# Filler matmuls on the tensor engine at the chunk ends of attention and in the routing tail before the expert loop

A Trainium2 kernel in raw Bass, reviewed for correctness before it was run.

## The reference

~~~python
import numpy as np
import jax
import jax.numpy as jnp
def _softmax(x, axis=-1):
    return jax.nn.softmax(x, axis=axis)
def _gelu(x):
    return jax.nn.gelu(x, approximate=True)
def _silu(x):
    return jax.nn.silu(x)
def _sigmoid(x):
    return jax.nn.sigmoid(x)
def _layernorm(x, axis=-1, eps=1e-05):
    m = jnp.mean(x, axis=axis, keepdims=True)
    v = jnp.var(x, axis=axis, keepdims=True)
    return (x - m) / jnp.sqrt(v + eps)
def _scatter_add(tgt, idx, src, axis=0):
    return tgt.at[idx].add(src)
def _segment_sum(src, seg, n):
    return jax.ops.segment_sum(src, seg, n)
kernel_name = 'mk_sandwich_d1_jaxref_r8_bd52fb'
def setup_inputs(seed: int=0):
    np.random.seed(seed)
    _w = jnp.asarray
    def _L0_attn_setup():
        import jax, jax.numpy as jnp
        import numpy as np
        B, S, E, H = (2, 256, 256, 16)
        NOPE, ROPE, VD = (128, 64, 128)
        QH = NOPE + ROPE
        LORA = 64
        ROPE_THETA = 10000.0
        EPS = 1e-06
        def _rope(xp, cos, sin):
            d2 = xp.shape[-1] // 2
            x1, x2 = (xp[..., :d2], xp[..., d2:])
            return jnp.concatenate([x1 * cos - x2 * sin, x2 * cos + x1 * sin], axis=-1)
        key = jax.random.key(seed)
        ks = jax.random.split(key, 5)
        sd = lambda n: 1.0 / np.sqrt(n)
        return {'x': jax.random.normal(ks[0], (B, S, E), jnp.float32), 'wq': jax.random.normal(ks[1], (E, H * QH), jnp.float32) * sd(E), 'wkv_a': jax.random.normal(ks[2], (E, LORA + ROPE), jnp.float32) * sd(E), 'wkv_b': jax.random.normal(ks[3], (LORA, H * (NOPE + VD)), jnp.float32) * sd(LORA), 'wo': jax.random.normal(ks[4], (H * VD, E), jnp.float32) * sd(H * VD), 'kv_norm_scale': jnp.ones((LORA,), jnp.float32)}
    _L0_attn_in = _L0_attn_setup()
    def _L0_ffn_setup():
        import jax, jax.numpy as jnp
        import numpy as np
        B, S, H = (1, 128, 256)
        F = 128
        E = 16
        K = 2
        NS = 1
        ROUTE_SCALE = 1.0
        key = jax.random.key(seed)
        ks = jax.random.split(key, 8)
        def w(k, shape, fan_in):
            return jax.random.normal(k, shape, jnp.float32) * fan_in ** (-0.5)
        return {'hidden_states': jax.random.normal(ks[0], (B, S, H), jnp.float32), 'gate_w': w(ks[1], (H, E), H), 'expert_bias': jnp.zeros((E,), jnp.float32), 'shared_gate_w': w(ks[2], (H, F * NS), H), 'shared_up_w': w(ks[3], (H, F * NS), H), 'shared_down_w': w(ks[4], (F * NS, H), F * NS), 'experts_gate_up': w(ks[5], (E, H, 2 * F), H), 'experts_down': w(ks[6], (E, F, H), F)}
    _L0_ffn_in = _L0_ffn_setup()
    _d = {'L0_attn_x': _L0_attn_in['x'], 'L0_attn_wq': _L0_attn_in['wq'], 'L0_attn_wkv_a': _L0_attn_in['wkv_a'], 'L0_attn_wkv_b': _L0_attn_in['wkv_b'], 'L0_attn_wo': _L0_attn_in['wo'], 'L0_attn_kv_norm_scale': _L0_attn_in['kv_norm_scale'], 'L0_ffn_gate_w': _L0_ffn_in['gate_w'], 'L0_ffn_expert_bias': _L0_ffn_in['expert_bias'], 'L0_ffn_shared_gate_w': _L0_ffn_in['shared_gate_w'], 'L0_ffn_shared_up_w': _L0_ffn_in['shared_up_w'], 'L0_ffn_shared_down_w': _L0_ffn_in['shared_down_w'], 'L0_ffn_experts_gate_up': _L0_ffn_in['experts_gate_up'], 'L0_ffn_experts_down': _L0_ffn_in['experts_down']}
    _x0 = _d['L0_attn_x']
    _d['L0_attn_x'] = jax.random.normal(jax.random.fold_in(jax.random.key(seed), 1), (1, 2048, 256), dtype=_x0.dtype)
    del _x0
    return _d
def reference(L0_attn_x, L0_attn_wq, L0_attn_wkv_a, L0_attn_wkv_b, L0_attn_wo, L0_attn_kv_norm_scale, L0_ffn_gate_w, L0_ffn_expert_bias, L0_ffn_shared_gate_w, L0_ffn_shared_up_w, L0_ffn_shared_down_w, L0_ffn_experts_gate_up, L0_ffn_experts_down):
    def _L0_attn_ref(x, wq, wkv_a, wkv_b, wo, kv_norm_scale):
        import jax, jax.numpy as jnp
        import numpy as np
        B, S, E, H = (2, 256, 256, 16)
        NOPE, ROPE, VD = (128, 64, 128)
        QH = NOPE + ROPE
        LORA = 64
        ROPE_THETA = 10000.0
        EPS = 1e-06
        def _rope(xp, cos, sin):
            d2 = xp.shape[-1] // 2
            x1, x2 = (xp[..., :d2], xp[..., d2:])
            return jnp.concatenate([x1 * cos - x2 * sin, x2 * cos + x1 * sin], axis=-1)
        b, s, _ = x.shape
        q = (x @ wq).reshape(b, s, H, QH).transpose(0, 2, 1, 3)
        q_nope, q_pe = (q[..., :NOPE], q[..., NOPE:])
        kva = x @ wkv_a
        ckv, k_pe = (kva[..., :LORA], kva[..., LORA:])
        ckv = ckv * jax.lax.rsqrt(jnp.mean(ckv * ckv, axis=-1, keepdims=True) + EPS)
        ckv = ckv * kv_norm_scale
        kv = (ckv @ wkv_b).reshape(b, s, H, NOPE + VD).transpose(0, 2, 1, 3)
        k_nope, v = (kv[..., :NOPE], kv[..., NOPE:])
        pos = jnp.arange(s, dtype=jnp.float32)
        inv = 1.0 / ROPE_THETA ** (jnp.arange(0, ROPE, 2, dtype=jnp.float32) / ROPE)
        ang = pos[:, None] * inv
        cos, sin = (jnp.cos(ang), jnp.sin(ang))
        q_pe = _rope(q_pe, cos, sin)
        k_pe = _rope(k_pe[:, None, :, :], cos, sin)
        qs = jnp.concatenate([q_nope, q_pe], axis=-1)
        ks_ = jnp.concatenate([k_nope, jnp.broadcast_to(k_pe, (b, H, s, ROPE))], axis=-1)
        scale = QH ** (-0.5)
        scores = jnp.einsum('bhqd,bhkd->bhqk', qs, ks_) * scale
        causal = jnp.tril(jnp.ones((s, s), dtype=bool))
        scores = jnp.where(causal, scores, jnp.finfo(scores.dtype).min)
        attn = jax.nn.softmax(scores, axis=-1)
        out = jnp.einsum('bhqk,bhkd->bhqd', attn, v)
        out = out.transpose(0, 2, 1, 3).reshape(b, s, H * VD)
        return out @ wo
    def _L0_ffn_ref(hidden_states, gate_w, expert_bias, shared_gate_w, shared_up_w, shared_down_w, experts_gate_up, experts_down):
        import jax, jax.numpy as jnp
        import numpy as np
        B, S, H = (1, 128, 256)
        F = 128
        E = 16
        K = 2
        NS = 1
        ROUTE_SCALE = 1.0
        b, s, h = hidden_states.shape
        x = hidden_states.reshape(-1, h)
        T = x.shape[0]
        router_logits = (x @ gate_w).astype(jnp.float32)
        scores = jax.nn.sigmoid(router_logits)
        _, selected = jax.lax.top_k(scores + expert_bias[None, :], K)
        top_scores = jnp.take_along_axis(scores, selected, axis=1)
        top_scores = top_scores / (top_scores.sum(-1, keepdims=True) + 1e-20)
        top_scores = top_scores * ROUTE_SCALE
        shared = jax.nn.silu(x @ shared_gate_w) * (x @ shared_up_w) @ shared_down_w
        comb = jnp.zeros((T, E), jnp.float32).at[jnp.arange(T)[:, None], selected].add(top_scores)
        routed = jnp.zeros_like(x)
        for e in range(E):
            gu = x @ experts_gate_up[e]
            g, u = jnp.split(gu, 2, axis=-1)
            routed = routed + comb[:, e:e + 1] * (jax.nn.silu(g) * u @ experts_down[e])
        return (shared + routed).reshape(b, s, h)
    x = L0_attn_x
    x = x + _layernorm(_L0_attn_ref(_layernorm(x, axis=-1), L0_attn_wq, L0_attn_wkv_a, L0_attn_wkv_b, L0_attn_wo, L0_attn_kv_norm_scale), axis=-1)
    x = x + _layernorm(_L0_ffn_ref(_layernorm(x, axis=-1), L0_ffn_gate_w, L0_ffn_expert_bias, L0_ffn_shared_gate_w, L0_ffn_shared_up_w, L0_ffn_shared_down_w, L0_ffn_experts_gate_up, L0_ffn_experts_down), axis=-1)
    return x
_drawn_inputs = setup_inputs
def setup_inputs(seed=0):
    import zlib
    import numpy as np
    out = dict(_drawn_inputs(seed))
    spreads = {'L0_attn_kv_norm_scale': (1.0, 0.2), 'L0_ffn_expert_bias': (0.0, 0.1)}
    factors = {}
    for name, (base, spread) in spreads.items():
        noise = np.random.default_rng([zlib.crc32(name.encode()), seed]).standard_normal(out[name].shape)
        drawn = base * np.exp(spread * noise) if base else spread * noise
        out[name] = jnp.asarray(drawn.astype(out[name].dtype))
    for name, factor in factors.items():
        out[name] = (out[name] * factor).astype(out[name].dtype)
    return out
~~~

## The kernel before

This version passed the check below.

Parts that the change does not touch are left out, as marked.

~~~python
from contextlib import ExitStack
import concourse.bass as bass
from concourse import mybir
F32 = mybir.dt.float32
F16 = mybir.dt.float16
BF16 = mybir.dt.bfloat16
U32 = mybir.dt.uint32
ALU = mybir.AluOpType
ACT = mybir.ActivationFunctionType
AX = mybir.AxisListType
P = 128
S, E = 2048, 256
NT = S // P
KE = E // P
H, NOPE, ROPE, VD, LORA = 16, 128, 64, 128, 64
QH = NOPE + ROPE
DK = LORA + ROPE
NP = H // 2
CQ = 512
NC = S // CQ
TC = CQ // P
HG = 4
NG = H // HG
QB = 4 * NG
NE, F = 16, 128
NX = NE + 1
TOPK = 2
MT = (TOPK * S + NE * (P - 1)) // P + 1
GT = NT + MT
XR = 4
SM_SCALE = float(QH) ** -0.5
LN_EPS, RMS_EPS = 1e-5, 1e-6
WS = 64.0
RAW = KE * 2 * F + E
LAG = 2
ST_RING, MX_RING, P_RING = 2, 2, 4
KT_AFTER, PE_AFTER = 7, 12
TURN_UNITS = [1, 2, 1, 0, 0, 1, 1, 1, 2, 1, 0, 0]
NEG = -1e30
ROOTS = 2 + (NT - TC) // 2
OUT_PARTS = [(g, j, j + TC // 2) for g in range(NC) for j in (0, TC // 2)]
C_ID, C_COS, C_SIN = 0, P, P + NT * ROPE // 2
C_SEL = C_SIN + NT * ROPE
C_BLK = C_SEL + 32
C_IOTA = C_BLK
C_TOK = C_IOTA + NE
C_ROW = C_TOK + NT
C_TILE = C_ROW + 2
C_END = C_TILE + MT
C_TAB = C_END
def attention_moe(nc, x, wq, wkv_a, wkv_b, wo, kv_scale, gate_w, bias, sh_gate, sh_up, sh_down,
                  ex_gu, ex_down, c32_d, c16_d, out):
    with ExitStack() as ctx:
        def sb(name, shape, dt=F32):
            return ctx.enter_context(nc.sbuf_tensor(name, shape, dt))
        def sem(name):
            return ctx.enter_context(nc.semaphore(name))
        c32 = sb("c32", [P, C_END])
        c16 = sb("c16", [P, 7 * P + H], BF16)
        kvs = sb("kvs", [P, LORA])
        biasb = sb("biasb", [P, NE])
# ... lines 62 to 65 left out
        WO = sb("WO", [P, NP, E])
# ... lines 67 to 102 left out
        A = sb("A", [P, 8192])
        B = sb("B", [P, 4096])
        C = sb("C", [P, 4096])
        D = sb("D", [P, 4096])
# ... lines 107 to 112 left out
        QT_A = A[:, :].bitcast(F16).rearrange("p (h w q) -> p h w q", h=H, w=2)
        QT_W = [w[:, :, :].rearrange("p a b -> p (a b)")[:, 0:8 * 2 * CQ].rearrange("p (h w q) -> p h w q", h=8, w=2)
# ... lines 115 to 141 left out
        OT = C[:, :]
# ... lines 143 to 157 left out
        tile_id = c32[:, C_TILE:C_END]
        identb, mask_qk, mask_kq, negident, zerob, before, onesb = (c16[:, i * P:(i + 1) * P] for i in range(7))
        of_head = c16[:, 7 * P:]
        xn2_d = nc.dram_tensor("xn2_rows", (S, E), F32, kind="Internal").ap()
        x1_d = nc.dram_tensor("x1_rows", (S, E), F32, kind="Internal").ap()
        res_d = nc.dram_tensor("results", (GT * P, E), F32, kind="Internal").ap()
        map_d = nc.dram_tensor("token_map", (NE * S, 1), F32, kind="Internal").ap()
        ps = ctx.enter_context(nc.psum_tensor("ps", [P, 8, 512], F32))
        BK_X, BK_O, BK_M = 4, 6, 7
# ... lines 167 to 209 left out
        CR_EXP, CR_PV, CR_SUM, CR_MX, CR_L, CR_O, CR = ST_RING, P_RING, P_RING, MX_RING, 2, 1, 2
# ... lines 211 to 235 left out
        HR = ROPE // 2
# ... lines 237 to 285 left out
        def _(sp):
# ... lines 287 to 296 left out
            sp.dma_start(map_d.rearrange("(p b c) o -> p b (c o)", p=P, c=P // 2),
                         zerob.bitcast(F32).unsqueeze(1).broadcast_to([P, NE * S // P // (P // 2), P // 2])
                         ).then_inc(map_zero, 16)
            sp.wait_ge(kfin_ready, 1)
# ... lines 301 to 345 left out
            for qc in range(NC):
# ... lines 347 to 355 left out
                for p in range(NP):
# ... lines 357 to 361 left out
                    if Q_IN_LOOP(qc):
                        G = (qc + 1) * NG + p // 2
# ... lines 364 to 416 left out
        def _(pool):
            def add_up(qc, p, half):
                KT = tiles_of(qc)
# ... lines 420 to 484 left out
        def _(act):
# ... lines 486 to 490 left out
            act.dma_start(c32[:, P:], c32_d[:, P:C_END]).then_inc(in_const, 16)
            act.dma_start(c16[:, :], c16_d.bitcast(BF16)).then_inc(in_const, 16)
            for a in range(2):
                hs = slice(a * H // 2, (a + 1) * H // 2)
# ... lines 495 to 574 left out
            def scores_to_probs(qc, p):
                KT = tiles_of(qc)
                n0 = first_kt(qc) + p * KT
                cuts = (KT // 2, KT - 5)
                G = (qc + 1) * NG + p // 2
# ... lines 580 to 730 left out
        def _(dve):
# ... lines 732 to 736 left out
            V = nc.vector
# ... lines 738 to 872 left out
            def maxima(qc, p, j):
                U = units(qc)
# ... lines 875 to 891 left out
            def pair(qc, p):
                KT = tiles_of(qc)
                nq, np_ = (qc, p + 1) if p < NP - 1 else (qc + 1, 0)
                ahead = nq < NC
                G = (qc + 1) * NG + p // 2
# ... lines 897 to 923 left out
            def part_sums(qc, p):
                dve.wait_ge(sum_done, CR_SUM + first_kt(qc) + (p + 1) * tiles_of(qc))
                V.tensor_reduce(Lp[:, bass.ds(2 * p, 2), :],
                                Pacc[:, p % 2].rearrange("p s (b c) -> p s b c", c=32),
                                AX.X, ALU.add, apply_transpose=True).then_inc(l_done, 1)
            def cut_expert(p, r):
                e = 2 * p + r
# ... lines 931 to 1133 left out
                V.tensor_tensor(scr[:, 320:336], end, n_tiles, ALU.subtract)
                link(V.tensor_scalar(scr[:, 336:352], iota, -float(S), float(NT * P), ALU.mult, ALU.add))
                link(V.scalar_tensor_tensor(out=scr[:, 352:368], in0=scr[:, 320:336], scalar=float(P),
                                            in1=scr[:, 336:352], op0=ALU.mult, op1=ALU.add))
                shift = scr[:, 1792:1792 + TOPK * NT * NE].rearrange("p (k t e) -> p k t e", k=TOPK, t=NT)
                for k in range(TOPK):
                    ins = V.tensor_tensor(shift[:, k], pick[:, k], scr[:, 352:368].unsqueeze(1).broadcast_to([P, NT, NE]),
                                          ALU.mult)
                link(ins)
                moved = scr[:, 1700:1700 + NT * TOPK].rearrange("p (t k) -> p t k", k=TOPK)
                for k in range(TOPK):
                    ins = V.tensor_reduce(moved[:, :, k], shift[:, k], AX.X, ALU.add)
                link(ins)
                V.tensor_tensor(res_i[:, :, :], moved, where[:, :, :], ALU.add).then_inc(res_ready, 1)
            def x_low(n, r):
                dve.wait_ge(exh_done, n + 1)
                V.tensor_tensor(xgl[:, r], ps[:, r, 0:E].rearrange("p (k c) -> p k c", k=KE), xgh[:, r],
                                ALU.subtract).then_inc(exl_done, 1)
            def product(n, r):
                dve.wait_ge(silu_done, n + 1)
                dve.wait_ge(ht_ready, n + 1)
                V.scalar_tensor_tensor(out=hx[:, r], in0=ps[:, 2 + r, F:2 * F], scalar=1 / WS, in1=sg[:, r],
                                       op0=ALU.mult, op1=ALU.mult).then_inc(h_ready, 1)
            def h_low(n, r):
                dve.wait_ge(hh_done, n + 1)
                V.tensor_tensor(hl[:, r], ps[:, 4 + r, 0:P], hh[:, r], ALU.subtract).then_inc(hl_done, 1)
            def step(n, r, k=None):
                if k is None or k < GT:
                    x_low(n, r % 2)
                if k is None or 0 <= k - 1 < GT:
                    product(n - 1, (r - 1) % 2)
                if k is None or 0 <= k - 2 < GT:
                    h_low(n - 2, r % 2)
            for k in range(XR):
                step(k, k, k)
                if k > 0:
                    (list_ends, list_of_tile, list_columns)[k - 1]()
            with dve.Fori(1, NT // XR - 1) as a:
                for r in range(XR):
                    step(XR * a + r, r)
            dve.wait_ge(tok_done, 1)
            V.tensor_copy(tok_i[:, :], ps[:, 0, E:E + MT]).then_inc(tok_ready, 1)
            with dve.Fori(NT // XR - 1, NT // XR + 3) as a:
                for r in range(XR):
                    step(XR * a + r, r)
            shares(NC - 1, 0)
            shares(NC - 1, 1)
            with dve.Fori(NT // XR + 3, NT // XR + 7) as a:
                for r in range(XR):
                    step(XR * a + r, r)
            result_rows()
            with dve.Fori(NT // XR + 7, GT // XR) as a:
                for r in range(XR):
                    step(XR * a + r, r)
            for k in range(GT, GT + 2):
                step(k, k % XR, k)
            def weighted(g, first, n):
                acc = parts_of(g, 0)
                for k in range(TOPK):
                    for j in range(first, n):
                        ins = V.scalar_tensor_tensor(out=acc[:, j], in0=parts_of(g, 2 + k)[:, j],
                                                     scalar=share[:, g * TC + j, k:k + 1], in1=acc[:, j],
                                                     op0=ALU.mult, op1=ALU.add)
                    link(ins)
                t0, t1 = g * TC + first, g * TC + n
                for t in range(t0, t1):
                    ins = V.bn_stats(st6[:, t, :], acc[:, t - g * TC])
                link(ins)
                for t in range(t0, t1):
                    ins = V.bn_aggr(mv[:, t, :], st6[:, t, :])
                link(ins)
                inv_std(t1, LN_EPS, src=mv[:, t0:t1, 1], first=t0)
                V.scalar_tensor_tensor(out=shiftb[:, t0:t1], in0=mv[:, t0:t1, 0], scalar=-1.0, in1=rstd[:, t0:t1],
                                       op0=ALU.mult, op1=ALU.mult).then_inc(shift_ready, 1)
            def residual(k, g, first, n):
                dve.wait_ge(normed, k + 1)
                acc = parts_of(g, 0)
                V.tensor_tensor(acc[:, first:n], acc[:, first:n], parts_of(g, 1)[:, first:n],
                                ALU.add).then_inc(out_ready, 1)
            for k, (g, first, n) in enumerate(OUT_PARTS):
                if first == 0:
                    dve.wait_ge(own_in[g], 32)
                dve.wait_ge(got_in[k], 16 * (n - first) * TOPK)
                weighted(g, first, n)
                if k:
                    residual(k - 1, *OUT_PARTS[k - 1])
            residual(len(OUT_PARTS) - 1, *OUT_PARTS[-1])
        @block.tensor
        def _(pe):
            T = nc.tensor
            def three(dst, ah, al, bh, bl, first=True, last=True):
                T.matmul(dst, ah, bh, start=first, stop=False)
                T.matmul(dst, ah, bl, start=False, stop=False)
                return T.matmul(dst, al, bh, start=False, stop=last)
            pe.wait_ge(in_ident, 16)
            pe.wait_ge(small_lo, 1)
            for t in range(NT + 1):
                if t < NT:
                    pe.wait_ge(xn_ready, t + 1)
                    if t >= 2:
                        pe.wait_ge(xl_done, t - 1)
                    for k in range(KE):
                        ins = T.transpose(ps[:, t % 2, k * P:(k + 1) * P], xn[:, t % 2, k * P:(k + 1) * P], ident)
                    ins.then_inc(xt_ready, 1)
                if t > 0:
                    u = t - 1
                    pe.wait_ge(xl_done, u + 1)
                    if u >= 2:
                        pe.wait_ge(kva_done, u - 1)
                    for k in range(KE):
                        tok = slice(u * P, (u + 1) * P)
                        ins = three(ps[:, 2 + u % 2, 0:DK], xnTh[:, k, tok], xnTl[:, k, tok],
                                    wsmh[:, k, 0:DK], wsml[:, k, 0:DK], k == 0, k == KE - 1)
                    ins.then_inc(kva_ready, 1)
            for h in range(H + 1):
                if h in (0, H // 2):
                    a = 2 * h // H
                    pe.wait_ge(in_wq[a], 16 * KE)
                    pe.wait_ge(in_wkvb[a], 16)
                    pe.wait_ge(in_wo[a], 16)
                if h < H:
                    if h >= 2:
                        pe.wait_ge(wt_done, h - 1)
                    b = 4 + h % 2
                    for k in range(KE):
                        T.transpose(ps[:, b, k * P:(k + 1) * P], wq_raw[:, k, h, 0:NOPE], ident)
                    for v in range(2):
                        ins = T.transpose(ps[:, b, 256 + v * LORA:256 + (v + 1) * LORA],
                                          wkvb_raw[0:LORA, h, v * NOPE:(v + 1) * NOPE], ident[0:LORA, 0:LORA])
                    ins.then_inc(wt_ready, 1)
                if h > 0:
                    g = h - 1
                    pe.wait_ge(wt_done, g + 1)
                    if g >= 2:
                        pe.wait_ge(wfl_done, g - 1)
                    b, w, o = 6 + g % 2, wT[:, g % 2, :], LORA * (g % 2)
                    for k in range(KE):
                        T.matmul(ps[:, b, k * LORA:(k + 1) * LORA], w[:, k * P:(k + 1) * P],
                                 w[:, 256:256 + LORA], start=True, stop=True)
                    T.matmul(ps[o:o + LORA, b, 128:384], w[:, 256 + LORA:384], wo_raw[:, g, :],
                             start=True, stop=True).then_inc(wf_ready, 1)
                    if g == KT_AFTER:
                        pe.wait_ge(kfin_ready, 1)
                        for t in range(NT):
                            ins = T.transpose(ps[:, t // TC, t % TC * P:(t % TC + 1) * P], kv[:, t, :], ident)
                            if t % TC == TC - 1:
                                ins.then_inc(kt_ready, 1)
            def turn_xn2(qc, k, bank):
                pe.wait_ge(xn2_ready, (qc + 1) * TC)
                src = ysb3 if qc == NC - 1 else yb
                for j in range(TC):
                    ins = T.transpose(ps[:, bank, j * P:(j + 1) * P], src[:, j, k * P:(k + 1) * P], ident)
                ins.then_inc(xt2_ready, 1)
            def logits(qc, bank):
                pe.wait_ge(x2l_done, (qc + 1) * KE)
                for j in range(TC):
                    for k in range(KE):
                        tok = slice(j * P, (j + 1) * P)
                        ins = three(ps[:, bank, j * NE:(j + 1) * NE], xn2_of(qc, 0)[:, k, tok], xn2_of(qc, 1)[:, k, tok],
                                    wsmh[:, k, DK:], wsml[:, k, DK:], k == 0, k == KE - 1)
                ins.then_inc(log_ready, 1)
            def ranks(qc, bank):
                pe.wait_ge(pickb_ready, qc + 1)
                pk = pickb[:, :, :].rearrange("p t e -> p (t e)")
                T.matmul(ps[:, bank, 64:64 + TC * NE], before, pk, start=True, stop=True)
                T.matmul(ps[:, bank, 64 + TC * NE:64 + 2 * TC * NE], onesb, pk, start=True,
                         stop=True).then_inc(rank_ready, 1)
            def project(G, b, bank):
                tok = slice(G // NG * CQ, (G // NG + 1) * CQ)
                cols = slice((G % NG * 4 + b) * P, (G % NG * 4 + b + 1) * P)
                for k in range(KE):
                    ins = three(ps[:, bank, :], WQh[:, k, cols], WQl[:, k, cols], xnTh[:, k, tok], xnTl[:, k, tok],
                                k == 0, k == KE - 1)
                ins.then_inc(qb_ready, 1)
            def project_half(G, i):
                tok = slice(G // NG * CQ + i * CQ // 2, G // NG * CQ + (i + 1) * CQ // 2)
                for x in range(2):
                    cols = slice((G % NG * 4 + 2 + x) * P, (G % NG * 4 + 3 + x) * P)
                    for k in range(KE):
                        ins = three(ps[:, BK_M, x * CQ // 2:(x + 1) * CQ // 2], WQh[:, k, cols], WQl[:, k, cols],
                                    xnTh[:, k, tok], xnTl[:, k, tok], k == 0, k == KE - 1)
                ins.then_inc(qb_ready, 1)
            def group_in(G):
                pe.wait_ge(lat_lo, 2 * G + 2)
                for i in range(4):
                    pe.wait_ge(*moved(G, i))
            def prime(r):
                for b in (2 * r, 2 * r + 1):
                    ins = T.matmul(ps[:, b, :], zerob, c16[:, 0:CQ], start=True, stop=True)
                ins.then_inc(primed, 1)
            def max_unit(qc, p, j):
                U = units(qc)
                if j == 0 and p % 2 == 0:
                    group_in(qc * NG + p // 2)
                s, i4, kc = j // (U // 2), j % (U // 2) // (qc + 1), j % (qc + 1)
                w = CQ if kc < qc else P * (i4 + 1)
                b = BK_X + j % MX_RING
                pe.wait_ge(mx_free, first_unit(qc) + p * U + j + 1)
                ins = T.matmul(ps[:, b, 0:w], qt(qc, 2 * p + s, 0)[:, i4 * P:(i4 + 1) * P],
                               KTh[:, kc * CQ:kc * CQ + w], start=True, stop=(kc < qc))
                if kc == qc:
                    ins = T.matmul(ps[:, b, w - P:w], identb, mask_qk, start=False, stop=True)
                ins.then_inc(mx_ready, 1)
            def spread(qc, p, s):
                k = 2 * (qc * NP + p) + s
                pe.wait_ge(m_ready, k + 1)
                for j in range(TC):
                    ins = T.matmul(ps[:, spread_bank(qc, p, s), j * P:(j + 1) * P],
                                   mrow[:, s, j:j + 1].broadcast_to([P, P]),
                                   negident, start=True, stop=True)
                ins.then_inc(wide_ready, 1)
            def scores(qc, p, kt, s):
                j = kt - TC * qc
                c0 = max(j, 0) * P
                keys = slice(kt * P, (kt + 1) * P)
                bk = 2 * (kt % ST_RING) + s
                qh, ql = (qt(qc, 2 * p + s, w)[:, c0:] for w in range(2))
                by_head = qc == kt == 0 and p
                if by_head and s == 0:
                    pe.wait_ge(head_seeded, p)
                if s == int(bool(by_head)):
                    pe.wait_ge(seeded, first_kt(qc) + p * tiles_of(qc) + kt + 1)
                for k, v in ((KTh, qh), (KTh, ql), (KTl, qh)):
                    ins = T.matmul(ps[:, bk, c0:], k[:, keys], v, start=False, stop=True, skip_group_check=True)
                if j >= 0:
                    ins = T.matmul(ps[:, bk, c0:c0 + P], identb, mask_kq, start=False, stop=True,
                                   skip_group_check=True)
                if s:
                    ins.then_inc(st_ready, 1)
            def values(qc, p, kt):
                KT = tiles_of(qc)
                c0 = max(kt - TC * qc, 0) * P
                if kt == 0:
                    pe.wait_ge(o_free, qc * NP + p + 1)
                    if qc == p == 0:
                        pe.wait_ge(wide_done, 2)
                    if qc and p == 0:
                        pe.wait_ge(z_ready, qc * TC)
                pe.wait_ge(exp_done, CR_EXP + first_kt(qc) + p * KT + kt + 1)
                for s in range(2):
                    ins = T.matmul(ps[LORA * s:LORA * (s + 1), BK_O, c0:], kv[:, kt, 0:LORA],
                                   Pr[:, kt % P_RING, s, c0:], start=(kt == 0), stop=(kt == KT - 1))
                ins.then_inc(pv_done, 1)
            def pair(qc, p):
                KT = tiles_of(qc)
                nq, np_ = (qc, p + 1) if p < NP - 1 else (qc + 1, 0)
                spreads = spread_slots(qc, p)
                G = (qc + 1) * NG + p // 2
                def between(slot):
                    if nq < NC and slot < 3 * KT:
                        for j in range(units_by(slot, qc, p), units_by(slot + 1, qc, p)):
                            max_unit(nq, np_, j)
                    if nq < NC and slot in spreads:
                        s = spreads.index(slot)
                        if s == 0 and Q_IN_LOOP(qc):
                            pe.wait_ge(rot_lo if p % 2 else lat_lo, 2 * G + 2)
                        elif s == 0 and qc == NC - 1 and p in (3, 4):
                            pe.wait_ge(x2l_done, (qc - 1) * KE + p - 2)
                        elif s == 0 and qc == NC - 1 and p == 5:
                            pe.wait_ge(log_out, qc)
                        else:
                            pe.wait_ge(wide_done, 2 * (nq * NP + np_) + s)
                        spread(nq, np_, s)
                    if Q_IN_LOOP(qc) and slot in (1, 8):
                        if slot == 8:
                            pe.wait_ge(rot_lo if p % 2 else lat_lo, 2 * G + 1)
                        elif p in (3, 4):
                            pe.wait_ge(x2l_done, (qc - 1) * KE + p - 2)
                        elif p == 5:
                            pe.wait_ge(log_out, qc)
                        elif p:
                            pe.wait_ge(wide_done, 2 * (qc * NP + p) + 2)
                        if p % 2:
                            project_half(G, slot // 8)
                        else:
                            project(G, slot // 8, BK_M)
                    if qc and 2 <= p <= 4 and slot == late(qc):
                        pe.wait_ge(wide_done, 2 * (nq * NP + np_) + 2)
                        if p <= 3:
                            turn_xn2(qc - 1, p - 2, BK_M)
                        if p == 4:
                            logits(qc - 1, BK_M)
                for kt in range(KT):
                    scores(qc, p, kt, 0)
                    between(3 * kt)
                    scores(qc, p, kt, 1)
                    between(3 * kt + 1)
                    if kt >= LAG:
                        values(qc, p, kt - LAG)
                    elif p:
                        values(qc, p - 1, KT - LAG + kt)
                    between(3 * kt + 2)
                between(3 * KT)
            pe.wait_ge(kl_done, NT // TC)
            pe.wait_ge(pe_lo, 4)
            pe.wait_ge(wfl_done, H)
            pe.wait_ge(in_const, 32)
            for G in range(2 * NG):
                for b in range(4):
                    if G:
                        pe.wait_ge(lat_lo if b < 2 else x_free, 2 * (G - 1) + b % 2 + 1)
                    project(G, b, b)
                    if b == 0 and G == 2 * NG - 1:
                        for s in range(2):
                            spread(0, 0, s)
                for j in first_units(G):
                    max_unit(0, 0, j)
            pe.wait_ge(lat_lo, 4 * NG)
            prime(0)
            pe.wait_ge(x_free, 4 * NG)
            prime(1)
            for qc in range(NC):
                KT = tiles_of(qc)
                for p in range(NP):
                    pair(qc, p)
                for kt in range(KT - LAG, KT):
                    values(qc, NP - 1, kt)
                def inv_spread(n):
                    if n >= 2:
                        pe.wait_ge(on_ready, qc * NP + n - 1)
                    for s in range(2):
                        h = 2 * n + s
                        ins = T.matmul(ps[LORA * s:LORA * (s + 1), inv_bank(n), :],
                                       of_head[0:3 * H, h:h + 1].broadcast_to([3 * H, LORA]), inv_rows[0:3 * H, :],
                                       start=True, stop=True)
                    ins.then_inc(spread_ready, 1)
                def out_product(j, n):
                    pe.wait_ge(on_ready, qc * NP + n + 1)
                    o = n * CQ + j * P
                    ins = T.matmul(ps[:, y_bank(j), 0:E], OT[:, o:o + P], WO[:, n, :],
                                   start=(n == 0), stop=(n == NP - 1))
                    if n == NP - 1:
                        ins.then_inc(mo_ready, 1)
                if qc < NC - 1:
                    prime(0)
                pe.wait_ge(l_done, CR_L + (qc + 1) * NP)
                pe.wait_ge(wide_done, min(2 * (qc + 1) * NP + 2, 2 * NC * NP))
                parts = Lp[:, :, :].rearrange("p h (j b) -> p h j b", b=4)
                for b in range(4):
                    ins = T.matmul(ps[32 * b:32 * b + 32, BK_M, 0:H * TC], quads, parts[:, :, :, b],
                                   start=True, stop=True)
                ins.then_inc(den_ready, 1)
                pe.wait_ge(o_free, CR_O + (qc + 1) * NP)
                pe.wait_ge(terms_ready, qc + 1)
                for j in range(TC):
                    ins = T.matmul(ps[0:3 * H, BK_O, j * P:(j + 1) * P],
                                   inv_terms[:, j, :, :].rearrange("p w h -> p (w h)"), identb,
                                   start=True, stop=True)
                ins.then_inc(turned_ready, 1)
                pe.wait_ge(inv_ready, qc + 1)
                pe.wait_ge(mx_free, CR_MX + (first_unit(qc + 1) + units(qc + 1) if qc < NC - 1 else first_unit(NC)))
                inv_spread(0)
                for n in range(NP):
                    if n + 1 < NP:
                        inv_spread(n + 1)
                    out_product(0, n)
                if qc:
                    ranks(qc - 1, 3)
                for j in range(1, TC):
                    for n in range(NP):
                        out_product(j, n)
                    if j == 1 and qc < NC - 1:
                        if qc:
                            pe.wait_ge(rank_read, qc)
                        prime(1)
                if qc < NC - 1:
                    pe.wait_ge(z_ready, qc * TC + 3)
            for k in range(KE):
                turn_xn2(NC - 1, k, 4 + k)
            logits(NC - 1, 6)
            ranks(NC - 1, 6)
            def turn_x(n, r, a, gathered):
                if gathered:
                    pe.wait_ge(xg_in[r], 16 * (a + 1 - NT // XR))
                else:
                    pe.wait_ge(row_in[r], 16 * (a + 1))
                pe.wait_ge(exl_done, n + 1)
                for k in range(KE):
                    ins = T.transpose(ps[:, r % 2, k * P:(k + 1) * P], xg[:, r, k * P:(k + 1) * P], ident)
                ins.then_inc(ex_ready, 1)
            def experts_of(a, tiles):
                return nc.values_load_multi_w_load_instructions(
                    expert_i[0:1, bass.ds((a - 1) * XR, tiles)], engines=[mybir.EngineType.PE],
                    min_val=0, max_val=NE,
                    skip_runtime_bounds_check_because="they are made as the least of a count and NE - 1")[1]
            def gate_up(n, r, e):
                pe.wait_ge(exl_done, CR + n + 1)
                pe.wait_ge(h_ready, n + 1)
                for k in range(KE):
                    w = slice(k * 2 * F, (k + 1) * 2 * F)
                    ins = three(ps[:, 2 + r, 0:2 * F], xgh[:, r, k], xgl[:, r, k], WEh[:, e, w], WEl[:, e, w],
                                k == 0, k == KE - 1)
                ins.then_inc(gu_ready, 1)
            def turn_h(n, r):
                pe.wait_ge(h_ready, CR + n + 1)
                pe.wait_ge(hl_done, n + 1)
                T.transpose(ps[:, 4 + r, 0:P], hx[:, r], ident).then_inc(ht_ready, 1)
            def down(n, r, e):
                pe.wait_ge(hl_done, CR + n + 1)
                pe.wait_ge(yo_ready, n + 1)
                w = slice(KE * 2 * F, KE * 2 * F + E)
                three(ps[:, 6 + r, 0:E], hh[:, r], hl[:, r], WEh[:, e, w], WEl[:, e, w]).then_inc(dn_done, 1)
            def step(n, r, a, experts, k=None, gathered=False):
                if k is None or k < GT:
                    turn_x(n, r, a, gathered)
                if k is None or 0 <= k - 1 < GT:
                    gate_up(n - 1, (r - 1) % 2, experts[XR + r - 1])
                if k is None or 0 <= k - 2 < GT:
                    turn_h(n - 2, r % 2)
                if k is None or 0 <= k - 3 < GT:
                    down(n - 3, (r - 3) % 2, experts[XR + r - 3])
            pe.wait_ge(raw_lo, 2 + NX)
            pe.wait_ge(where_ready, NC)
            shared = [NE] * 2 * XR
            for k in range(XR):
                step(k, k, 0, shared, k)
            with pe.Fori(1, NT // XR - 1) as a:
                for r in range(XR):
                    step(XR * a + r, r, a, shared)
            pe.wait_ge(sel_ready, 1)
            pe.wait_ge(exl_done, NT - XR + 1)
            pe.wait_ge(map_back, 16)
            for k in range(2):
                ins = T.matmul(ps[:, 0, E:E + MT], mapf[:, k, :], sel_t[:, k, :], start=(k == 0), stop=(k == 1))
            ins.then_inc(tok_done, 1)
            pe.wait_ge(tok_ready, 1)
            for r in range(XR):
                step(NT - XR + r, r, NT // XR - 1, shared)
            with pe.Fori(NT // (2 * XR), GT // (2 * XR)) as b:
                experts = experts_of(2 * b, 3 * XR)
                for h in range(2):
                    for r in range(XR):
                        step(XR * (2 * b + h) + r, r, 2 * b + h, experts[XR * h:], gathered=True)
            experts = experts_of(GT // XR, XR)
            for k in range(GT, GT + 3):
                step(k, k % XR, GT // XR, experts, k)
def constants():
    import numpy as np
    c = np.zeros((P, C_TAB + 2 * S), np.float32)
    c[:, C_ID:C_ID + P] = np.eye(P)
    pos = np.arange(S, dtype=np.float32)
    inv = np.float32(1.0) / np.float32(10000.0) ** (np.arange(0, ROPE, 2, dtype=np.float32) / np.float32(ROPE))
    ang = pos[:, None] * inv.astype(np.float32)
    cos, sin = np.cos(ang).astype(np.float32), np.sin(ang).astype(np.float32)
    c[:, C_COS:C_SIN] = cos.reshape(NT, P, ROPE // 2).transpose(1, 0, 2).reshape(P, -1)
    c[:, C_SIN:C_SEL] = np.concatenate([-sin, sin], 1).reshape(NT, P, ROPE).transpose(1, 0, 2).reshape(P, -1)
    c[:, C_SEL:C_BLK] = np.tile(np.eye(32, dtype=np.float32), (4, 1))
    c[:, C_TAB:] = np.tile(np.stack([cos.T, sin.T], 1) / np.float32(WS), (4, 1, 1)).reshape(P, -1)
    c[:, C_IOTA:C_TOK] = np.arange(NE)
    c[:, C_TOK:C_ROW] = np.arange(P)[:, None] + P * np.arange(NT)
    c[:, C_ROW:C_TILE] = np.arange(P)[:, None] + P * np.arange(2)
    c[:, C_TILE:C_END] = np.arange(MT)
    row, col = np.arange(P)[:, None], np.arange(P)[None]
    negident = -1.0 * (row == col)
    b16 = np.concatenate([row == col, (col > row) * NEG, (col < row) * NEG, negident, np.zeros((P, P)), row < col,
                          np.ones((P, P)), row % H == np.arange(H)[None]], 1)
    return c, (b16.astype(np.float32).view(np.uint32) >> 16).astype(np.uint16)
_INS = ['L0_attn_x', 'L0_attn_wq', 'L0_attn_wkv_a', 'L0_attn_wkv_b', 'L0_attn_wo', 'L0_attn_kv_norm_scale',
        'L0_ffn_gate_w', 'L0_ffn_expert_bias', 'L0_ffn_shared_gate_w', 'L0_ffn_shared_up_w',
        'L0_ffn_shared_down_w', 'L0_ffn_experts_gate_up', 'L0_ffn_experts_down']
def kernel(**inputs):
    import numpy as _np
    import concourse.bacc as _bacc
    from concourse import mybir as _mybir
    from concourse.bass_utils import run_bass_kernel_spmd as _run
    nc = _bacc.Bacc("TRN2", target_bir_lowering=False, num_devices=1)
    arrays, args = {}, []
    given = {name: _np.ascontiguousarray(inputs[name]) for name in _INS}
    given["table_f32"], given["table_bf16"] = constants()
    for name, a in given.items():
        arrays[f"in_{name}"] = a
        args.append(nc.dram_tensor(f"in_{name}", a.shape, _mybir.dt.from_np(a.dtype), kind="ExternalInput").ap())
    args.append(nc.dram_tensor("out_0", (1, S, E), F32, kind="ExternalOutput").ap())
    attention_moe(nc, *args)
    r = _run(nc, [arrays], core_ids=[0])
    return r.results[0]["out_0"]
~~~

## The change

The tensor engine idles at each query chunk's end while the softmax denominators are inverted, and again while the last chunk is normalised and routed. The change fills those waits with matmuls of the zero block against constants already in SBUF, so that the array's clock gate should not fall back to half rate before the next dense burst. The helper `stay_busy(times)` writes zeros to PSUM bank 2, which holds no live data at those points. It adds no wait and signals no semaphore, so the existing synchronisation stays as it was.

~~~diff
--- before.py
+++ after.py
@@ -1320,8 +1320,11 @@
             def prime(r):
                 for b in (2 * r, 2 * r + 1):
                     ins = T.matmul(ps[:, b, :], zerob, c16[:, 0:CQ], start=True, stop=True)
                 ins.then_inc(primed, 1)
+            def stay_busy(times):
+                for _ in range(times):
+                    T.matmul(ps[:, 2, :], zerob, c16[:, 0:CQ], start=True, stop=True)
             def max_unit(qc, p, j):
                 U = units(qc)
                 if j == 0 and p % 2 == 0:
                     group_in(qc * NG + p // 2)
@@ -1465,22 +1468,25 @@
                     if n == NP - 1:
                         ins.then_inc(mo_ready, 1)
                 if qc < NC - 1:
                     prime(0)
+                stay_busy(5 if qc < NC - 1 else 16)
                 pe.wait_ge(l_done, CR_L + (qc + 1) * NP)
                 pe.wait_ge(wide_done, min(2 * (qc + 1) * NP + 2, 2 * NC * NP))
                 parts = Lp[:, :, :].rearrange("p h (j b) -> p h j b", b=4)
                 for b in range(4):
                     ins = T.matmul(ps[32 * b:32 * b + 32, BK_M, 0:H * TC], quads, parts[:, :, :, b],
                                    start=True, stop=True)
                 ins.then_inc(den_ready, 1)
                 pe.wait_ge(o_free, CR_O + (qc + 1) * NP)
+                stay_busy(10)
                 pe.wait_ge(terms_ready, qc + 1)
                 for j in range(TC):
                     ins = T.matmul(ps[0:3 * H, BK_O, j * P:(j + 1) * P],
                                    inv_terms[:, j, :, :].rearrange("p w h -> p (w h)"), identb,
                                    start=True, stop=True)
                 ins.then_inc(turned_ready, 1)
+                stay_busy(3)
                 pe.wait_ge(inv_ready, qc + 1)
                 pe.wait_ge(mx_free, CR_MX + (first_unit(qc + 1) + units(qc + 1) if qc < NC - 1 else first_unit(NC)))
                 inv_spread(0)
                 for n in range(NP):
@@ -1497,12 +1503,16 @@
                             pe.wait_ge(rank_read, qc)
                         prime(1)
                 if qc < NC - 1:
                     pe.wait_ge(z_ready, qc * TC + 3)
+            stay_busy(18)
             for k in range(KE):
                 turn_xn2(NC - 1, k, 4 + k)
+            stay_busy(5)
             logits(NC - 1, 6)
+            stay_busy(17)
             ranks(NC - 1, 6)
+            stay_busy(11)
             def turn_x(n, r, a, gathered):
                 if gathered:
                     pe.wait_ge(xg_in[r], 16 * (a + 1 - NT // XR))
                 else:
~~~

## The check

The check is the build for the chip, then a run in the instruction-level simulator with its race detector on. The run must end, and the outputs must be finite and agree with the reference within bounds. The ways it can end:

A. it passes
B. a data race: two accesses to the same memory (SBUF, PSUM or DRAM) that nothing orders, a PSUM bank conflict among them
C. a semaphore race: a wait that different increments can meet, or an increment or clear that is not ordered with a wait and can change what the wait sees
D. deadlock or hang: instructions wait on each other for ever, whether the build finds the cycle, the simulator stops, or the run times out
E. NaN or inf turns up in an output or on the way
F. wrong values: finite, but they differ from the reference by more than the check allows
G. a read of memory that was never written or still holds another tile's data, or an access out of bounds
H. the build refuses the kernel: no space, an operand or instruction that the hardware rules do not allow, or a check of the builder such as low-precision accumulation
I. the chip stops the program with an error

## The review, before the run

The only new effects are PE writes to `ps[:, 2, :]` and PE reads of `zerob` and `c16[:, 0:CQ]`. The question is who else owns bank 2 at each call.

**Bank 2 at a chunk's end: earlier readers.** Scores use `bk = 2 * (kt % ST_RING) + s` with `ST_RING` 2, so bank 2 holds head 0 of every odd tile. If `tiles_of(qc)` is 4, 8, 12, 16, the last tile is odd and lands in banks 2 and 3. Before the first filler, PE runs `values(qc, NP - 1, kt)` up to `KT - 1`. Each call waits `exp_done, CR_EXP + first_kt(qc) + p * KT + kt + 1`, so the last exponential has read bank 2. The old `prime(1)` relied on the same ordering.

**Bank 2 at a chunk's end: seeds of the next chunk.** Scores accumulate with `start=False` onto a seed, so zeros written over a seed would give wrong values. The seeding code is hidden. However, `prime(1)` itself zeroes banks 2 and 3 with `start=True`, and it comes after every filler in the chunk for `qc < NC - 1`. A seed written before `prime(1)` would already have been destroyed in the version that passed. Seeds for bank 2 must therefore follow the second `primed` increment, after the fillers. `prime(0)` touches only banks 0 and 1, which may be seeded while the fillers run; those are different banks.

**Written bits.** The Trainium skill's PSUM page says a starting matmul clears the bits of its own bank in the quadrants it writes. Bank 2 is then fully written again, so its bits end up set. `prime(1)` repeats this before any seed, and after the last chunk `gate_up` opens with `k == 0` as start. No group is open in bank 2: `project` and `prime` end theirs with `stop=True`, and scores pass `skip_group_check=True`.

**Other results at the boundary.** Denominators are in `BK_M` (7), the turned inverses in `BK_O` (6), ranks in bank 3. `inv_spread(0)` waits on `mx_free`, which points to banks 4 and 5; its readers finish before `out_product(0, NP - 1)` passes `on_ready`.

`y_bank` is hidden and deserves the least trust, since `stay_busy(18)` follows the last `out_product` while those outputs may still be read. It takes only `j`. With `qc = 0`, `prime(1)` overwrites banks 2 and 3 right after `j == 1` with no wait on `z_ready` or `rank_read`, so `y_bank(0)` and `y_bank(1)` cannot be bank 2. Tiles 2 and 3 are written after `prime(1)`, and their starting matmuls would clear written bits there that the seeds need. The waits `z_ready, qc * TC + 3` and, for `BK_O`, `z_ready, qc * TC` fit banks 4 to 7.

**Tail.** `turn_xn2(NC - 1, k, 4 + k)` uses banks 4 and 5; `logits` and `ranks` use bank 6. The earlier `ranks(qc - 1, 3)` is in bank 3. The next user of bank 2 is `gate_up` on `2 + r`, issued later by PE itself. Its readers wait on later signals, such as `gu_ready` from its last matmul. PE matmuls complete in program order, so the unsignalled fillers are covered.

**Semaphores and deadlock.** The helper has no `then_inc` and no wait, so every count is unchanged: `primed` still gains 2 per boundary. A wait before a filler still precedes its original consumer in PE order. Fillers finish unaided, so no cycle is possible.

**Operands.** The matmul has the form of `prime`: bf16, K = M = 128, N = 512, one full bank. `c16` was awaited by `in_const, 32`. Its blocks `before` and `onesb` serve until the final `ranks`. An unseen overwrite of `c16` at the very end would matter to `stay_busy(11)`, but no visible code writes it after the load.

**Numerics.** No consumer reads the zeros, so outputs do not change. The remaining risk is an omitted line that uses bank 2 as scratch in the tail.

A 91%, B 4%, C 0.5%, D 1%, E 0.5%, F 1.5%, G 0.5%, H 0.5%, I 0.5%

Forecast: A.

## The result

The version passed the check. It also gave the right result on a Trainium2 chip.

## An earlier try

An earlier version of this change failed with a data race:

~~~text
PsumBankConflict: PSUM bank conflict (core 0): PE WRITE(ps) and the earlier DVE READ(ps) both use PSUM bank 3, partitions 0-31, and nothing orders them: the earlier instruction is DVE instruction #1415 and engine PE is only synchronized with DVE instructions through #1404. Two engines may not access one 2048-byte PSUM bank within the same 32-partition quadrant at the same time, reads included and whether or not their bytes overlap (here partitions 0-127 on DVE and 0-127 on PE): the bank is one single-ported RAM per partition and the hardware does not arbitrate. On trn2 the NEFF runs to completion and NRT reports TRAINIUM_NC_ERROR_TYPE_PSUM_COLLISION (NRT_EXEC_COMPLETED_WITH_ERR, code 1004), a colliding read can return corrupted data and a colliding Activation or DVE write is mostly dropped; measured for every pairing of a PE write, an Activation read or write and a DVE read or write in one block, clean across quadrants and across banks. Order the two with a semaphore wait, or put them on different banks. (neuron-cc's scheduler fences such pairs, in a pass concourse does not run; Tile serializes the accesses to each PSUM bank.)
[cut]
~~~

From that version to this one:

~~~diff
--- before.py
+++ after.py
@@ -1317,19 +1317,19 @@
                 pe.wait_ge(lat_lo, 2 * G + 2)
                 for i in range(4):
                     pe.wait_ge(*moved(G, i))
             def prime(r):
                 for b in (2 * r, 2 * r + 1):
                     ins = T.matmul(ps[:, b, :], zerob, c16[:, 0:CQ], start=True, stop=True)
                 ins.then_inc(primed, 1)
             def stay_busy(times):
                 for _ in range(times):
-                    T.matmul(ps[:, 3, :], zerob, c16[:, 0:CQ], start=True, stop=True)
+                    T.matmul(ps[:, 2, :], zerob, c16[:, 0:CQ], start=True, stop=True)
             def max_unit(qc, p, j):
                 U = units(qc)
                 if j == 0 and p % 2 == 0:
                     group_in(qc * NG + p // 2)
                 s, i4, kc = j // (U // 2), j % (U // 2) // (qc + 1), j % (qc + 1)
                 w = CQ if kc < qc else P * (i4 + 1)
                 b = BK_X + j % MX_RING
                 pe.wait_ge(mx_free, first_unit(qc) + p * U + j + 1)
                 ins = T.matmul(ps[:, b, 0:w], qt(qc, 2 * p + s, 0)[:, i4 * P:(i4 + 1) * P],
~~~

## Which parts matter

Each of these was run through the same check:

- the change without its part at lines 1469 to 1469 (from `pe.wait_ge(l_done, CR_L + (qc + 1) * NP)`) of the kernel before: passed the check
- the change without its part at lines 1477 to 1477 (from `pe.wait_ge(terms_ready, qc + 1)`) of the kernel before: passed the check

## Why

The helper adds PE writes to PSUM bank 2 and PE reads of blocks of `c16`, and nothing else. It has no wait and no `then_inc`, so every semaphore count stays as it was in the version that passed. What has to hold is that nobody else owns bank 2 at any of the seven calls.

**Fillers at a chunk's end, against earlier reads.** Scores use `bk = 2 * (kt % ST_RING) + s`, so head 0 of odd tiles lies in bank 2. Before the first filler, PE has issued the last `values(qc, NP - 1, kt)`, which waits for `exp_done` at `CR_EXP + first_kt(qc) + p * KT + kt + 1` with `kt = KT - 1`. That count covers the exponential of the last tile. A filler placed ahead of that loop would have had no such wait (not run).

**Fillers at a chunk's end, against seeds.** Scores accumulate with `start=False` onto a seeded bank. For `qc < NC - 1` the three fillers stand before `prime(1)`, which itself overwrites banks 2 and 3 and then raises `primed`. Any seed laid in bank 2 before `prime(1)` would already have been lost in the old kernel, so the seeds must come later. Bank 0 or 1 would have been a bad choice, because `prime(0)` has already released them when the fillers run. A filler after `prime(1)` could have erased seeds of bank 2. Neither was run.

**Fillers after the last chunk.** The last out-products, transposes, logits and ranks use other banks: `4 + k` for the transposes and 6 for logits and ranks. `y_bank` is left out above. For 0 and 1 the later `prime(1)` rules out bank 2, and for 2 and 3 a bank-2 output would clear written bits that the seeds need. The next user of bank 2 is `gate_up`, on PE itself. It opens with start at `k == 0`, and its readers wait for signals raised by later PE work.

**The earlier try.** It differed only in the bank: `ps[:, 3, :]`. The detector stopped on a PE write against an earlier DVE read of bank 3, both on partitions 0-127. The message does not name the lines.

The code points to the ranks. `ranks(qc - 1, 3)` runs in every chunk but the first, and its result is protected by `pe.wait_ge(rank_read, qc)`. That wait stands under `if j == 1 and qc < NC - 1`. At `qc = 3` (`NC` is 4) PE writes ranks for chunk 2 into bank 3 and never takes that wait. The remaining out-products wait only on `on_ready` counts that the first row of products has already met, and then `stay_busy(18)` writes. In bank 3 that would meet the read of those ranks, which no PE wait shown orders. In bank 2 the passing run found no such read.

**Numbers.** `prime` uses the same operands. The constant block holds masks of `NEG = -1e30`, which is finite, so its product with `zerob` is zero. No code shown reads the fillers' zeros in any case.

**Parts left out.** Without the first filler (5 or 16), and without `stay_busy(10)`, the kernel still passed. So neither is needed for correctness. The other five calls were not left out one at a time.

**Not settled.** The DVE code that reads bank 3 and the definitions of `y_bank`, `inv_bank` and `spread_bank` are left out, so the match to the ranks is read from the PE side alone. No timing is shown, so whether the fillers make the kernel faster is open.

## On a chip

The version gave the right result on a Trainium2 chip, so correctness there has a run behind it, but neither that run nor the simulator pass shows the purpose being met. The Trainium skill's page "TensorE: Matmul & The Clock Gate" says the array's clock follows recent activity in a free-running window, so whether these filler counts keep it at full rate needs a profile, and none is shown.

## The review in hindsight

The review was right. The step that decided it was the argument from `prime(1)`: "A seed written before `prime(1)` would already have been destroyed in the version that passed." It replaced the hidden seeding code with a fact that the visible code proves. The wait on `exp_done` before the first filler closed the other side.

It also placed "The earlier `ranks(qc - 1, 3)`" in bank 3 and so kept it apart from the fillers. It did not go on to see that the read of those ranks has no PE wait in the last chunk. That was not needed for bank 2, but it is the likely reason why bank 2 fits and bank 3 does not; the earlier try shows a conflict in bank 3 without naming the line.

One statement goes further than the code. The review says that `inv_spread(0)` waits on `mx_free`, "which points to banks 4 and 5". The same wait also stands ahead of the out-products, so it may serve `y_bank` instead, and `inv_bank` could be another pair. The conclusion survives, because every filler stands either before `inv_spread(0)` or after the out-products, which have waited for all of `on_ready`.

## What to carry to other kernels

When work is added only to keep an engine busy, treat its scratch output as a real write: for each call, find the last access of that PSUM bank by another engine, read or write, and the wait on the writing engine that covers it, and check what the bank must still hold for later work. Look above all at the last trip of a loop, where a guard such as `qc < NC - 1` drops a wait that earlier trips take. A bank that is free at most calls is not enough: changing only the bank number, from 3 to 2, separated the run with a bank conflict from the run that passed.
